# A change to a kernel

A Trainium2 kernel in Tile. Each change is traced through the code before it is run; then its result is given, and at the end why.

## The inputs

From the reference program:

~~~python
kernel_name = 'mk_xattn_seq_d1_seqx_r4_95ed9b'
~~~

The reference program's inputs, by name, type and shape:

~~~text
x: float32 [4, 512, 512]
ctx_2048: float32 [4, 512, 512]
mask_BxS2_bf1: bool [4, 512]
L0_xattn_ln1_w: float32 [512]
L0_xattn_ln1_b: float32 [512]
L0_xattn_q_w: float32 [512, 512]
L0_xattn_q_b: float32 [512]
L0_xattn_k_w: float32 [512, 512]
L0_xattn_k_b: float32 [512]
L0_xattn_v_w: float32 [512, 512]
L0_xattn_v_b: float32 [512]
L0_xattn_cproj_w: float32 [512, 512]
L0_xattn_cproj_b: float32 [512]
L0_xattn_ln2_w: float32 [512]
L0_xattn_ln2_b: float32 [512]
L0_xattn_fc_w: float32 [512, 2048]
L0_xattn_fc_b: float32 [2048]
L0_xattn_proj_w: float32 [2048, 512]
L0_xattn_proj_b: float32 [512]
~~~

## The kernel

This version passes the check below.

~~~python
from contextlib import ExitStack
import numpy as np
import concourse.bass as bass
import concourse.tile as tile
from concourse import mybir
from concourse.bass import ts
from concourse.masks import make_identity
from concourse._compat import with_exitstack
F32 = mybir.dt.float32
U8 = mybir.dt.uint8
AF = mybir.ActivationFunctionType
ALU = mybir.AluOpType
PSUM = bass.MemoryType.PSUM
FMAX = float(np.finfo(np.float32).max)
EPS = 1e-5
P = 128
B, L, D, H = 4, 512, 512, 16
HD = D // H
INNER = 4 * D
NT = L // P
ND = D // P
NG = ND
HG = H // NG
NF = INNER // P
NQ = 4
FQ = NF // NQ
NI = P // HD
NW = B * NG
AHEAD = 3
LAG = 4
ON_PE = (0, 3, 6)
WARM = 14
PW = 2 * NT * HG * HD
LN1W, LN1B, QB, KB, LN2W, LN2B, FCB = 0, 4, 8, 12, 16, 20, 24
NVEC = 24 + NF
@with_exitstack
def xattn_block(ctx: ExitStack, tc: tile.TileContext, x, encT, mask, q_w, k_w, v_w, c_w, fc_w, p_w, vecs, rows, out):
    nc = tc.nc
    scale = float(np.float32(1.0) / np.sqrt(HD).astype(np.float32))
    const = ctx.enter_context(tc.tile_pool(name="const", bufs=1))
    one = ctx.enter_context(tc.tile_pool(name="one", bufs=1))
    two = ctx.enter_context(tc.tile_pool(name="two", bufs=2))
    kqp = ctx.enter_context(tc.tile_pool(name="kqp", bufs=4))
    five = ctx.enter_context(tc.tile_pool(name="five", bufs=5))
    six = ctx.enter_context(tc.tile_pool(name="six", bufs=6))
    tiles = ctx.enter_context(tc.tile_pool(name="tiles", bufs=4))
    small = ctx.enter_context(tc.tile_pool(name="small", bufs=4))
    ps_sc = ctx.enter_context(tc.tile_pool(name="ps_sc", bufs=1, space=PSUM))
    ps_acc = ctx.enter_context(tc.tile_pool(name="ps_acc", bufs=4, space=PSUM))
    ctx.enter_context(tc.manual_schedule())
    ident = const.tile([P, P], F32, tag="ident", name="ident")
    vec = const.tile([P, NVEC], F32, tag="vec", name="vec")
    row = const.tile([P, 3, D], F32, tag="row", name="row")
    m8 = const.tile([P, B, L], U8, tag="m8", name="m8")
    nhalf = const.tile([P, NT], F32, tag="nhalf", name="nhalf")
    wc = const.tile([P, ND, D], F32, tag="wc", name="wc")
    S = {}
    def acc_tile(name):
        return ps_acc.tile([P, D], F32, tag="acc", name=name)
    def ln_stat(key, t, src):
        if t == 0:
            S["mv", key] = small.tile([P, NT, 2], F32, tag="mv", name=f"mv{key[0]}_{key[1]}")
        st = small.tile([P, 6], F32, tag="st", name=f"st{key[0]}_{key[1]}_{t}")
        nc.vector.bn_stats(st, src)
        nc.vector.bn_aggr(S["mv", key][:, t, :], st)
    def ln_rs(key):
        ve = small.tile([P, NT], F32, tag="ve", name=f"ve{key[0]}_{key[1]}")
        nc.gpsimd.tensor_scalar(ve, S["mv", key][:, :, 1], EPS, 1.0, ALU.add, ALU.mult)
        rs = small.tile([P, NT], F32, tag="rs", name=f"rs{key[0]}_{key[1]}")
        nc.gpsimd.tensor_tensor(rs, ve, nhalf, ALU.pow)
        S["rs", key] = rs
    def ln_norm(key, t, dst, src):
        nc.vector.tensor_scalar(
            dst, src, S["mv", key][:, t, 0:1], S["rs", key][:, t : t + 1], ALU.subtract, ALU.mult
        )
    def ln_turn(key, d, xn, dst):
        w, bi = (LN1W, LN1B) if key[0] == 1 else (LN2W, LN2B)
        tp = acc_tile(f"tp{key[0]}_{key[1]}_{d}")
        for t in range(NT):
            nc.tensor.transpose(tp[:, ts(t, P)], xn[t][:, ts(d, P)], ident)
        wd, bd = vec[:, w + d : w + d + 1], vec[:, bi + d : bi + d + 1]
        if d % 2:
            nc.vector.tensor_scalar(dst[:, d, :], tp, wd, bd, ALU.mult, ALU.add)
        else:
            nc.scalar.activation(dst[:, d, :], tp, AF.Identity, bias=bd, scale=wd)
    def queue(b):
        return nc.gpsimd if b else nc.sync
    def load_enc(b):
        S["eT", b] = one.tile([P, ND, L], F32, tag="encT", name=f"encT_{b}")
        for d in range(ND):
            queue(b).dma_start(out=S["eT", b][:, d, :], in_=encT[b, ts(d, P), :])
    def load_x(b):
        S["xn", b] = [tiles.tile([P, D], F32, tag="xn", name=f"xn1_{b}_{t}") for t in range(NT)]
        for t in range(NT):
            queue(b).dma_start(out=S["xn", b][t], in_=x[b, ts(t, P), :])
    def ln1(b):
        xn = S["xn", b]
        for t in range(NT):
            ln_stat((1, b), t, xn[t])
        ln_rs((1, b))
        for t in range(NT):
            ln_norm((1, b), t, xn[t], xn[t])
    def ln1_turn(b, d):
        if d == 0:
            S["xT", b] = one.tile([P, ND, L], F32, tag="xT", name=f"xT_{b}")
        ln_turn((1, b), d, S["xn", b], S["xT", b])
    def make_mb(b):
        mb = one.tile([P, L], F32, tag="mb", name=f"mb_{b}")
        nc.vector.tensor_scalar(mb, m8[:, b, :], 0.0, FMAX, ALU.is_equal, ALU.mult)
        S["mb", b] = mb
    def load_w(w, queue=nc.gpsimd, names=("wk", "wq", "wv")):
        g = w % NG
        for n, src in (("wk", k_w), ("wq", q_w), ("wv", v_w)):
            if n in names:
                S[n, w] = two.tile([P, ND, P], F32, tag=n, name=f"{n}_{w}")
                queue.dma_start(out=S[n, w], in_=src[:, g, :, :])
    def prep_k(w):
        b, g = divmod(w, NG)
        kT = kqp.tile([P, L], F32, tag="kT", name=f"kT_{w}")
        acc = acc_tile(f"acck_{w}")
        for d in range(ND):
            nc.tensor.matmul(acc, S["wk", w][:, d, :], S["eT", b][:, d, :], start=(d == 0), stop=(d == ND - 1))
        nc.scalar.activation(kT, acc, AF.Identity, bias=vec[:, KB + g : KB + g + 1], scale=1.0)
        S["kT", w] = kT
    def prep_q(w):
        b, g = divmod(w, NG)
        qT = kqp.tile([P, L], F32, tag="qT", name=f"qT_{w}")
        acc = acc_tile(f"accq_{w}")
        for d in range(ND):
            nc.tensor.matmul(acc, S["wq", w][:, d, :], S["xT", b][:, d, :], start=(d == 0), stop=(d == ND - 1))
        nc.vector.tensor_scalar(qT, acc, vec[:, QB + g : QB + g + 1], -scale, ALU.add, ALU.mult)
        S["qT", w] = qT
    def prep_v(w):
        b, g = divmod(w, NG)
        v = five.tile([P, NT, P], F32, tag="v", name=f"v_{w}")
        acc = acc_tile(f"accv_{w}")
        for t in range(NT):
            for d in range(ND):
                nc.tensor.matmul(
                    acc[:, ts(t, P)], S["eT", b][:, d, ts(t, P)], S["wv", w][:, d, :],
                    start=(d == 0), stop=(d == ND - 1),
                )
        bias = row[:, 0, ts(g, P)]
        nc.vector.tensor_tensor(
            v, acc.rearrange("p (t f) -> p t f", t=NT), bias[:, None, :].broadcast_to([P, NT, P]), ALU.add
        )
        S["v", w] = v
    def scores(w, qt):
        if qt == 0:
            S["sums", w] = small.tile([P, NT, HG], F32, tag="sums", name=f"sums_{w}")
        qT, kT, sums = S["qT", w], S["kT", w], S["sums", w]
        sc = ps_sc.tile([P, HG, L], F32, tag="sc", name=f"sc_{w}_{qt}")
        for h in range(HG):
            r = slice(h * HD, (h + 1) * HD)
            nc.tensor.matmul(sc[:, h, :], qT[r, ts(qt, P)], kT[r, :], start=True, stop=True)
        ps = []
        for h in range(HG):
            s = six.tile([P, L], F32, tag="s", name=f"s_{w}_{qt}_{h}")
            mn = small.tile([P, 1], F32, tag="mn", name=f"mn_{w}_{qt}_{h}")
            nc.vector.tensor_tensor_reduce(
                out=s, in0=sc[:, h, :], in1=S["mb", w // NG], scale=1.0, scalar=FMAX,
                op0=ALU.add, op1=ALU.min, accum_out=mn,
            )
            nc.scalar.activation(s, s, AF.Exp, bias=mn, scale=-1.0, accum_out=sums[:, qt, h : h + 1])
            ps.append(s)
        S["ps", w, qt] = ps
    def turn(w, qt):
        half, q = divmod(qt, 2)
        if 2 * w + half in ON_PE:
            if q == 0:
                S["pT", w, half] = two.tile([P, 2, NT, HG, P], F32, tag="tb", name=f"pT_{w}_{half}")
            for h in range(HG):
                tp = acc_tile(f"tpp_{w}_{qt}_{h}")
                for t in range(NT):
                    nc.tensor.transpose(tp[:, ts(t, P)], S["ps", w, qt][h][:, ts(t, P)], ident)
                o = S["pT", w, half][:, q, :, h, :]
                if h % 2:
                    nc.vector.tensor_copy(o, tp.rearrange("p (t q) -> p t q", t=NT))
                else:
                    nc.scalar.copy(o, tp.rearrange("p (t q) -> p t q", t=NT))
            return
        if q == 0:
            S["tb", w, half] = two.tile([P, NI, PW + 2 * HD], F32, tag="tb", name=f"tb_{w}_{half}")
        tb = S["tb", w, half]
        tv = tb[:, :, :PW].rearrange("p j (a t h q) -> p a h t j q", a=2, t=NT, h=HG)
        for h in range(HG):
            nc.vector.transpose(tv[:, q, h], S["ps", w, qt][h])
        rs = two.tile([P, HG], F32, tag="rsq", name=f"rsq_{w}_{qt}")
        nc.vector.reciprocal(rs, S["sums", w][:, qt, :])
        rr = two.tile([P, HG, HD], F32, tag="rrq", name=f"rrq_{w}_{qt}")
        nc.vector.tensor_copy(rr, rs[:, :, None].broadcast_to([P, HG, HD]))
        nc.vector.transpose(tb[:, :, PW + q * HD : PW + (q + 1) * HD], rr.rearrange("p h d -> p (h d)"))
        if q == 0:
            return
        pT = one.tile([P, NI, PW + 2 * HD], F32, tag="pT", name=f"pT_{w}_{half}")
        for d in range(NI):
            for i in (0, 2, 1, 3):
                j = (i + d) % NI
                nc.sync.dma_start(out=pT[ts(j, HD), i], in_=tb[ts(i, HD), j])
        S["pT", w, half] = pT
    def over_sums(w, half):
        if 2 * w + half not in ON_PE:
            return
        rs = small.tile([P, 2 * HG], F32, tag="rsum", name=f"rsum_{w}_{half}")
        nc.vector.reciprocal(rs, S["sums", w][:, 2 * half : 2 * half + 2, :].rearrange("p t h -> p (t h)"))
        rr = one.tile([P, 2 * HG, HD], F32, tag="rr", name=f"rr_{w}_{half}")
        nc.vector.tensor_copy(rr, rs[:, :, None].broadcast_to([P, 2 * HG, HD]))
        S["rr", w, half] = rr.rearrange("p a d -> p (a d)")
    def turn_sums(w, half):
        if 2 * w + half not in ON_PE:
            return
        tp = acc_tile(f"tpr_{w}_{half}")
        for q in range(2):
            nc.tensor.transpose(tp[:, ts(q, P)], S["rr", w, half][:, ts(q, P)], ident)
        rb = one.tile([P, 2 * P], F32, tag="rb", name=f"rb_{w}_{half}")
        nc.scalar.copy(rb, tp[:, : 2 * P])
        S["rb", w, half] = rb
    def attend(w, half):
        b, g = divmod(w, NG)
        if g == 0 and half == 0:
            S["oT", b] = one.tile([P, NG, L], F32, tag="oT", name=f"oT_{b}")
        v, pT = S["v", w], S["pT", w, half]
        on_pe = 2 * w + half in ON_PE
        av = acc_tile(f"av_{w}_{half}")
        o = S["oT", b][:, g, ts(half, 2 * P)]
        if on_pe:
            shape, kw = "p (a q) -> p a q", dict(a=2)
            p = [[pT[:, :, t, h, :] for h in range(HG)] for t in range(NT)]
            r = S["rb", w, half].rearrange(shape, **kw)
        else:
            shape, kw = "p (a i q) -> p a i q", dict(a=2, i=NI)
            pv = pT[:, :, :PW].rearrange("p i (a t h q) -> p t h a i q", a=2, t=NT, h=HG)
            p = [[pv[:, t, h] for h in range(HG)] for t in range(NT)]
            r = pT[:, :, PW:].rearrange("p i (a q) -> p a i q", a=2)
        for t in range(NT):
            for h in range(HG):
                nc.tensor.matmul(
                    av[ts(h, HD), : 2 * P].rearrange(shape, **kw), v[:, t, ts(h, HD)], p[t][h],
                    start=(t == 0), stop=(t == NT - 1),
                )
        nc.vector.tensor_tensor(o.rearrange(shape, **kw), av[:, : 2 * P].rearrange(shape, **kw), r, ALU.mult)
    def load_hid(b, ts_):
        for t in ts_:
            S["hid", b, t] = six.tile([P, D], F32, tag="hid", name=f"hid_{b}_{t}")
            nc.gpsimd.dma_start(out=S["hid", b, t], in_=x[b, ts(t, P), :])
        for t in ts_:
            nc.gpsimd.tensor_tensor(S["hid", b, t], S["hid", b, t], row[:, 1, :], ALU.add)
    def cproj(b, t):
        acc = acc_tile(f"accc_{b}_{t}")
        for g in range(NG):
            nc.tensor.matmul(acc, S["oT", b][:, g, ts(t, P)], wc[:, g, :], start=(g == 0), stop=(g == NG - 1))
        h = S["hid", b, t]
        nc.vector.tensor_tensor(h, acc, h, ALU.add)
        ln_stat((2, b), t, h)
    def ln2(b):
        for f in range(FQ - 1):
            load_fc(b, f)
        ln_rs((2, b))
        S["yn", b] = [tiles.tile([P, D], F32, tag="xn", name=f"xn2_{b}_{t}") for t in range(NT)]
        for t in range(NT):
            h = S["hid", b, t]
            ln_norm((2, b), t, S["yn", b][t], h)
            nc.gpsimd.tensor_tensor(h, h, row[:, 2, :], ALU.add)
    def ln2_turn(b, d):
        if d == 0:
            S["yT", b] = one.tile([P, ND, L], F32, tag="yT", name=f"yT_{b}")
        ln_turn((2, b), d, S["yn", b], S["yT", b])
    def load_fc(b, f):
        S["fw", b, f] = tiles.tile([P, ND, P], F32, tag="fw", name=f"fw_{b}_{f}")
        nc.gpsimd.dma_start(out=S["fw", b, f], in_=fc_w[:, f, :, :])
    def load_p(b, f):
        S["pw", b, f] = tiles.tile([P, D], F32, tag="pw", name=f"pw_{b}_{f}")
        nc.gpsimd.dma_start(out=S["pw", b, f], in_=p_w[ts(f, P), :])
    def fc(b, f):
        q, k = divmod(f, FQ)
        if f + FQ - 1 < NF:
            load_fc(b, f + FQ - 1)
        if k == 0:
            S["gT", b, q] = two.tile([P, FQ, L], F32, tag="gT", name=f"gT_{b}_{q}")
        acc = acc_tile(f"accf_{b}_{f}")
        for d in range(ND):
            nc.tensor.matmul(acc, S["fw", b, f][:, d, :], S["yT", b][:, d, :], start=(d == 0), stop=(d == ND - 1))
        nc.scalar.activation(
            S["gT", b, q][:, k, :], acc, AF.Gelu_apprx_tanh, bias=vec[:, FCB + f : FCB + f + 1], scale=1.0
        )
        if q == 0:
            load_p(b, f)
    def proj(b, q, t):
        acc = acc_tile(f"accp_{b}_{q}_{t}")
        for k in range(FQ):
            nc.tensor.matmul(
                acc, S["gT", b, q][:, k, ts(t, P)], S["pw", b, q * FQ + k], start=(k == 0), stop=(k == FQ - 1)
            )
        h = S["hid", b, t]
        nc.vector.tensor_tensor(h, acc, h, ALU.add)
        if q == NQ - 1:
            nc.sync.dma_start(out=out[b, ts(t, P), :], in_=h)
        elif t == NT - 1:
            for k in range(FQ):
                load_p(b, (q + 1) * FQ + k)
    CHAIN, TURN = 3.4, 0.5
    def do(fn):
        return [(0.0, fn)]
    def A(w):
        if w >= NW:
            return []
        return do(lambda: load_w(w + 1) if w + 1 < NW else None) + [
            (CHAIN, lambda: prep_k(w)),
            (CHAIN, lambda: prep_q(w)),
            (CHAIN, lambda: prep_v(w)),
        ]
    def C(b):
        return [(CHAIN, lambda t=t: cproj(b, t)) for t in range(NT)]
    def turns1(b):
        return [(TURN, lambda d=d: ln1_turn(b, d)) for d in range(ND)]
    def turns2(b):
        return [(TURN, lambda d=d: ln2_turn(b, d)) for d in range(ND)]
    def FC(b, q):
        return [(CHAIN, lambda f=f: fc(b, f)) for f in range(q * FQ, (q + 1) * FQ)]
    def PJ(b, q):
        return [(CHAIN, lambda t=t: proj(b, q, t)) for t in range(NT)]
    def inputs(b):
        return do(lambda: load_x(b)), do(lambda: ln1(b)), turns1(b), do(lambda: load_enc(b))
    def run(work, budget=None):
        spent = 0.0
        while work and (budget is None or spent + work[0][0] / 2 <= budget):
            cost, fn = work.pop(0)
            fn()
            spent += cost
        return spent
    load_w(0, nc.sync, ("wk",))
    nc.scalar.dma_start(out=vec, in_=vecs)
    make_identity(nc, ident)
    nc.gpsimd.memset(nhalf, -0.5)
    load_enc(0)
    load_w(0, nc.sync, ("wv",))
    load_x(0)
    load_w(0, nc.sync, ("wq",))
    warm = acc_tile("warm")
    for _ in range(WARM):
        nc.tensor.matmul(warm[:, :P], ident, ident, start=True, stop=True)
    nc.sync.dma_start(out=row, in_=rows[None, :, :].broadcast_to([P, 3, D]))
    nc.sync.dma_start(out=m8, in_=mask[None, :, :].broadcast_to([P, B, L]))
    load_w(1)
    ln1(0)
    prep_k(0)
    prep_v(0)
    prep_k(1)
    prep_v(1)
    run(turns1(0))
    make_mb(0)
    prep_q(0)
    first = [[] for _ in range(NW)]
    later = [[] for _ in range(NW)]
    x1, x2, x3, x4 = inputs(1)
    first[0] = do(lambda: load_w(2)) + [(CHAIN, lambda: prep_q(1))] + x1 + A(2) + A(3)[:2]
    first[1] = x2 + [(CHAIN, lambda: prep_q(3))] + x3 + A(3)[-1:] + x4
    later[1] = A(4)
    first[2] = A(5)
    first[3] = A(6)
    for b in range(1, B):
        w = b * NG
        p = b - 1
        x1, x2, x3, x4 = inputs(b + 1) if b + 1 < B else ([], [], [], [])
        lo, hi = (do(lambda p=p, r=r: load_hid(p, r)) for r in ((0, 1), (2, 3)))
        a3 = A(w + AHEAD)
        p3 = PJ(b - 2, 3) if b > 1 else []
        first[w - 1] += x1
        if b + 1 < B:
            first[w] = x2 + lo + a3[:-1] + p3 + x3 + hi + a3[-1:] + x4
            p3 = []
        else:
            first[w] = lo + a3[:-1] + p3[:2] + hi + a3[-1:]
            p3 = p3[2:]
        later[w] = C(p)
        a3 = A(w + 1 + AHEAD) or p3
        first[w + 1] = do(lambda p=p: ln2(p)) + a3[:-1] + turns2(p) + a3[-1:] + FC(p, 0) + FC(p, 1)
        first[w + 2] = A(w + 2 + AHEAD) + PJ(p, 0) + FC(p, 2)
        f3 = FC(p, 3)
        first[w + 3] = A(w + 3 + AHEAD) + PJ(p, 1) + f3[:2]
        if b + 1 < B:
            first[w + 3] += PJ(p, 2) + f3[2:]
    nc.gpsimd.dma_start(out=wc, in_=c_w)
    for w in range(NW):
        if w and w % NG == 0:
            make_mb(w // NG)
        work, rest = first[w], later[w]
        share = sum(c for c, _ in work + rest) / NT
        due = 0.0
        for qt in range(NT):
            u = w * NT + qt
            ready = u >= LAG and u % 2 == 0
            at = divmod((u - LAG) // 2, 2)
            if ready:
                turn_sums(*at)
            scores(w, qt)
            if ready:
                attend(*at)
            if qt == 2:
                work, rest = work + rest, []
            due += share / 2
            due -= run(work, due)
            turn(w, qt)
            if u % 2 == 1:
                over_sums(w, qt // 2)
            due += share / 2
            due -= run(work, due)
        run(work + rest)
    b = B - 1
    p2, p3 = PJ(b - 1, 2), PJ(b - 1, 3)
    run(p2[:2])
    turn_sums(NW - 1, 0)
    attend(NW - 1, 0)
    run(p2[2:] + f3[2:])
    turn_sums(NW - 1, 1)
    attend(NW - 1, 1)
    load_hid(b, (0, 1))
    run(p3[:2])
    load_hid(b, (2, 3))
    run(C(b))
    ln2(b)
    run(p3[2:])
    run(turns2(b))
    f3 = FC(b, 3)
    run(FC(b, 0) + FC(b, 1) + PJ(b, 0) + FC(b, 2) + PJ(b, 1) + f3[:2] + PJ(b, 2) + f3[2:] + PJ(b, 3))
def kernel(**inputs):
    import concourse.bacc as bacc
    from concourse.bass_utils import run_bass_kernel_spmd
    a = {k.replace("L0_xattn_", ""): np.ascontiguousarray(v) for k, v in inputs.items()}
    def chunks(v):
        return v.reshape(-1, P).T
    def by_partition(w):
        return np.ascontiguousarray(w.reshape(-1, P, w.shape[1]).transpose(1, 0, 2))
    def by_chunk(w):
        return np.ascontiguousarray(w.reshape(-1, P, w.shape[1] // P, P).transpose(1, 2, 0, 3))
    arrays = {
        "x": a["x"],
        "encT": np.ascontiguousarray(a["ctx_2048"].transpose(0, 2, 1)),
        "mask": a["mask_BxS2_bf1"].view(np.uint8),
        "q_w": by_chunk(a["q_w"]),
        "k_w": by_chunk(a["k_w"]),
        "v_w": by_chunk(a["v_w"]),
        "c_w": by_partition(a["cproj_w"]),
        "fc_w": by_chunk(a["fc_w"]),
        "p_w": a["proj_w"],
        "vecs": np.ascontiguousarray(
            np.concatenate([chunks(a[n]) for n in ("ln1_w", "ln1_b", "q_b", "k_b", "ln2_w", "ln2_b", "fc_b")], axis=1)
        ),
        "rows": np.stack([a["v_b"], a["cproj_b"], a["proj_b"]]),
    }
    arrays = {f"{n}_dram": v for n, v in arrays.items()}
    nc = bacc.Bacc("TRN2", target_bir_lowering=False, num_devices=1)
    args = [
        nc.dram_tensor(n, v.shape, mybir.dt.from_np(v.dtype), kind="ExternalInput").ap() for n, v in arrays.items()
    ]
    args.append(nc.dram_tensor("out_dram", (B, L, D), F32, kind="ExternalOutput").ap())
    with tile.TileContext(nc) as tc:
        xattn_block(tc, *args)
    r = run_bass_kernel_spmd(nc, [arrays], core_ids=[0])
    return r.results[0]["out_dram"]
~~~

## The check

Each version is built for the chip and then run in the instruction-level simulator with its race detector on. The run must end, and the outputs must be finite and agree with the reference within bounds. A version can fail by a data race, a semaphore race, a deadlock, NaN or inf, wrong values, a read of memory that it has not written, or a refusal by the build. The simulator fills memory that was never written with NaN and refuses most reads of bytes that still belong to an earlier tile. Tile gives a tile its slot at its first write; tiles of one tag take their slots in the order in which the code first writes them, while other ready work may be reordered; a deadlock over slots is found when the kernel is built.

## Change 1, to the kernel above

~~~diff
--- before.py
+++ after.py
@@ -353,8 +353,8 @@
     first = [[] for _ in range(NW)]
     later = [[] for _ in range(NW)]
     x1, x2, x3, x4 = inputs(1)
-    first[0] = do(lambda: load_w(2)) + [(CHAIN, lambda: prep_q(1))] + x1 + A(2) + A(3)[:2]
-    first[1] = x2 + [(CHAIN, lambda: prep_q(3))] + x3 + A(3)[-1:] + x4
+    first[0] = do(lambda: load_w(2)) + [(CHAIN, lambda: prep_q(1))] + x1 + A(2)
+    first[1] = x2 + A(3) + x3 + x4
     later[1] = A(4)
     first[2] = A(5)
     first[3] = A(6)
@@ -370,11 +370,10 @@
             first[w] = x2 + lo + a3[:-1] + p3 + x3 + hi + a3[-1:] + x4
             p3 = []
         else:
-            first[w] = lo + a3[:-1] + p3[:2] + hi + a3[-1:]
-            p3 = p3[2:]
+            first[w] = lo + a3 + hi
         later[w] = C(p)
         a3 = A(w + 1 + AHEAD) or p3
-        first[w + 1] = do(lambda p=p: ln2(p)) + a3[:-1] + turns2(p) + a3[-1:] + FC(p, 0) + FC(p, 1)
+        first[w + 1] = do(lambda p=p: ln2(p)) + a3[:3] + turns2(p) + a3[3:] + FC(p, 0) + FC(p, 1)
         first[w + 2] = A(w + 2 + AHEAD) + PJ(p, 0) + FC(p, 2)
         f3 = FC(p, 3)
         first[w + 3] = A(w + 3 + AHEAD) + PJ(p, 1) + f3[:2]
@@ -394,12 +393,15 @@
             if ready:
                 turn_sums(*at)
             scores(w, qt)
-            if ready:
+            late = w >= NG
+            if ready and not late:
                 attend(*at)
             if qt == 2:
                 work, rest = work + rest, []
             due += share / 2
             due -= run(work, due)
+            if ready and late:
+                attend(*at)
             turn(w, qt)
             if u % 2 == 1:
                 over_sums(w, qt // 2)
@@ -408,10 +410,10 @@
         run(work + rest)
     b = B - 1
     p2, p3 = PJ(b - 1, 2), PJ(b - 1, 3)
-    run(p2[:2])
+    run(p2[:1])
     turn_sums(NW - 1, 0)
     attend(NW - 1, 0)
-    run(p2[2:] + f3[2:])
+    run(p2[1:] + f3[2:])
     turn_sums(NW - 1, 1)
     attend(NW - 1, 1)
     load_hid(b, (0, 1))
~~~

### Trace

1. The hunks, in order.
 - `first[0]`/`first[1]`: all of `A(3)` now sits between `x2` and `x3`. Tags wk/wq/wv, kT, qT, v, acc.
 - Last pass of the `b` loop: `first[w]` becomes `lo + a3 + hi`. The `p3[:2]` items leave it and `p3` keeps all four entries. Tags hid, acc.
 - `first[w + 1]`: split at `a3[:3]`/`a3[3:]`.
 - Main loop: for `w >= NG`, `attend` follows the first `run(work, due)`. Tags acc, oT, pT, tb, rb, v.
 - Tail: one PJ item instead of two before `turn_sums(NW - 1, 0)`.

2. First hunk. `A(3)` is load_w(4), prep_k(3), prep_q(3), prep_v(3). load_w(4) needs the `two` slots of wk_2, wq_2 and wv_2; `A(2)` ends with prep_v(2) and stands earlier. prep_q(3) reads `S["xT", 0]` ahead of `x3`, which makes xT_1 in the single xT slot. prep_k(3) and prep_v(3) read encT_0 ahead of `x4`. The order is consistent; w=3's operands are ready before `scores(3, 0)`.

3. Moved attend: can a cproj read an oT column before attend writes it? With LAG = 4, attend(w-1, 0) falls at qt=0 of w and attend(w-1, 1) at qt=2. `work + rest` is joined at qt=2, so C(p) can now start ahead of attend(w-1, 1), which writes columns 256 to 511. cproj(p, 0) and cproj(p, 1) read columns 0 to 255 only; cproj(p, 2) would be too early.

4. The budget for w=4: costs are 3.4·3 + 2.0 + 13.6 = 25.8, so share is 6.45 and each half 3.225.
 - qt=0: prep_k, balance -0.175; then prep_q, balance -0.35.
 - qt=1: due 2.875 runs four turns and hi, leaving 0.875; then 4.1 runs prep_v and x4, leaving 0.7.
 - qt=2: due 3.925 runs cproj(0, 0); the next needs 3.4 + 1.7 = 5.1, too much. attend(3, 1) follows.

 cproj(0, 0) reads columns 0 to 127, written at qt=0. Safe.

5. For w=8: `p3 = PJ(0, 3)` adds 13.6, total 39.4, half 4.925. By the end of qt=1 the work has reached all four proj(0, 3, t), balance -0.7. At qt=2 due 4.225 runs the turns, hi and prep_v; no cproj precedes attend(7, 1). Safe.

6. For w=12: first is `lo + a3 + hi`, 10.2, plus C(2) 13.6 gives 23.8, half 2.975.
 - qt=0: prep_k, then prep_q, balance -0.85.
 - qt=1: due 2.125 runs prep_v, balance -1.275; hi costs 0 but 3.4 exceeds 2.125, so it waits. Then 1.7 runs hi, and work is empty.
 - qt=2: due 4.675 runs cproj(2, 0), then stops at 5.1. attend(11, 1) follows; the second run does cproj(2, 1).

 The columns are safe on all three boundaries.

7. Slots around the moved attend. v has 5 buffers: during w, v_{w-1} to v_{w+3} are live, exactly five, and v_{w-2} had its last attend at qt=2 of w-1. pT has one slot off `ON_PE`: it is rewritten at odd qt, after the attend at the preceding even qt. rb is used only by the `ON_PE` halves 0, 3 and 6, whose attends come at w=1, 2 and 4, one at a time. These close by count.

8. Second hunk: who frees the hid slots that hi needs? `S["hid", b, t] = six.tile([P, D], F32, tag="hid", ...)` has 6 slots. A hid tile lives from its load to `nc.sync.dma_start(out=out[b, ts(t, P), :], in_=h)` in proj(b, 3, t).
 - b=1 of the loop: lo and hi load hid_0_0 to hid_0_3, four slots.
 - b=2: lo loads hid_1_0 and hid_1_1 (six held); `p3 = PJ(0, 3)` finishes all of hid_0; then hi loads hid_1_2 and hid_1_3. Four are held afterwards.
 - b=3: lo loads hid_2_0 and hid_2_1, six held. hi then writes hid_2_2 and hid_2_3, which need the slots of two hid_1 tiles.

9. When are hid_1 tiles last read? PJ(1, 0) is in first[10], PJ(1, 1) and PJ(1, 2) in first[11]; none of these stores, since q is below NQ-1. PJ(1, 3) is the `p3` of b=3. Before the change `p3[:2]` ran ahead of hi and freed hid_1_0 and hid_1_1. Now it runs nowhere in first[12]: `a3 = A(w + 1 + AHEAD) or p3` is A(16) = [] or p3, so all four go into first[13], after `ln2(2)`.

10. Is that a true cycle or only a late load? hid_2_2's DMA waits for the release of hid_1_0. The release waits for proj(1, 3, 0)'s add on VectorE and its store. In written order, cproj(2, 2) in w=12 has `nc.vector.tensor_tensor(h, acc, h, ALU.add)` on hid_2_2, ahead of that proj's add on the same engine. The Trainium skill (PSUM page) calls VectorE's queue strict FIFO, so proj's add cannot overtake it. `run(work + rest)` at the end of w=12 forces all of C(2) out before any first[13] item. Hence hid_2_2 waits for proj(1, 3, 0), which waits for cproj(2, 2), which waits for hid_2_2.

11. Could reordering escape? `tc.manual_schedule()` is entered; its definition is not printed, and its name together with the budgeted interleaving indicates written order. On that order the cycle is closed, and a build-time slot check finds it. GpSimd too is held at hi's load of hid_2_2, ahead of ln2(2)'s `ln_rs`.

12. Remaining places. The `a3[:3]`/`a3[3:]` split is the same as `[:-1]`/`[-1:]` for four entries, both for A lists and for p3. In the tail, the remaining PJ(2, 2) items still precede `f3[2:]`, and `p3[:2]` still precedes `load_hid(b, (2, 3))` there, the very pattern dropped at w=12.

13. Weighing: the moved attend holds by budget arithmetic, with the tightest stop at 5.1 against 4.675. The hid tag needs eight live tiles in six slots at w=12, with the freeing work written after the work that waits. That is independent of timing, and is met at build before any value is computed. The forecast is a deadlock over hid slots.

Verdict before the run: it deadlocks (chance of passing: 4 in 100).

### Result

The version deadlocked.

~~~text
DeadlockException: Deadlock detected!
Tile hid_2_2_4117 (needed by I-4118, InstDMACopy from kernel.py::245) is waiting for a slot of tag 'hid' of pool 'six' (bufs=6); all of that tag's slots are held by hid_1_0_2688, hid_1_1_2690, hid_1_2_2863, hid_1_3_2865, hid_2_0_4003, hid_2_1_4005.
Tile av_12_0_4315 (needed by I-4316, InstMatmult from kernel.py::237) is waiting for a slot of tag 'acc' of pool 'ps_acc' (bufs=4); all of that tag's slots are held by accc_2_2_4212, accc_2_3_4247, accp_1_3_0_4300, accp_1_3_1_4307.
If the tiles on a line above must be live at the same time, raise bufs= for their tag or give some of them another tag.
  line 459, in kernel: with tile.TileContext(nc) as tc:
~~~

## Trying a fix

Steps 8 to 10 found this: hid_2_2 waits while hid_1_0 to hid_1_3, hid_2_0 and hid_2_1 hold all 6 slots. The second line, av_12_0 short of one of 4 acc slots, is the same stall: accc_2_2, accc_2_3, accp_1_3_0 and accp_1_3_1 await VectorE.

~~~diff
--- before.py
+++ after.py
@@ -371,5 +371,6 @@
             p3 = []
         else:
-            first[w] = lo + a3 + hi
+            first[w] = lo + a3 + p3[:2] + hi
+            p3 = p3[2:]
         later[w] = C(p)
         a3 = A(w + 1 + AHEAD) or p3
~~~

Two stores of hid_1 tiles now precede hi, so hid_2_2 and hid_2_3 find slots: six held, never eight. At w=12 the half-share becomes 3.825; at qt=2 only cproj(2, 0) runs before attend(11, 1), however the 5.1 against 5.1 comparison rounds. The stores may queue behind pT transfers awaiting that attend, but nothing before it needs hid_2_2. The last two proj items precede turns2(2) and FC(2, 0). The remaining risk is a second, hidden stall. Chance of passing: 91 in 100.

The patched version passed the check.

The pass confirms that freeing two `hid` slots before `hi` lets the build order everything; the patched version was not run on a chip. The patch cures the fault for the check. It gives up only taking `p3[:2]` out of `first[w]`. That cproj(2, 0) alone precedes attend(11, 1) rests on recounting, and no run tested the moved attend alone. The tail already has this order, so nothing else needs mending.

## Why change 1 failed

The rule, from the message and the code, is that the work which frees a slot must not itself wait, through the order of an engine's queue or through data, directly or in several steps, for an instruction that waits for that slot. Here the add of proj(1, 3, 0) stands on VectorE behind the add of cproj(2, 2), which waits for hid_2_2. Before the change, `p3[:2]` ahead of `hi` protected the last pass: two tiles of the previous batch were stored and released before two new ones were asked for.

On a chip. The build stops while the instructions are being ordered, so no program exists and nothing reaches a chip.

The trace in hindsight. The forecast was right. Steps 8 to 10 decided it, and they hold.

Step 7 is false where it says pT is "rewritten at odd qt, after the attend at the preceding even qt". The attend at even u is of half (u-4)/2. Half 2's pT DMAs are issued at u=5 and half 1 is attended at u=6, so the write is coded before the read and is held back by the single slot.

Step 11 rested on the unprinted `manual_schedule`; the message bears out the written order. The budget sums of steps 4 to 6 recount correctly. Step 6's are for the failing version: with `p3[:2]` back, the half share at w=12 is 3.825, and again only cproj(2, 0) comes ahead of the second attend. The patched version's pass agrees with that order but tests none of the sums by itself.

To carry over. When work that frees a pool's slots is moved later in a hand-ordered schedule, count the tag's live tiles at each new load, and check that neither the last use of the tile whose slot it takes, nor anything which that use waits for, stands in a queue behind an instruction that waits for the new tile. A last use that is merely coded later does no harm if it can still run, as the pT tiles show.
